# A change to a kernel

A Trainium2 kernel in raw Bass. Each change is traced through the code before it is run; then its result is given, and at the end why.

## The inputs

From the reference program:

~~~python
kernel_name = 'mk_conv_attn_hybrid_d2_conv_nchw768_r2_216f9c'
~~~

The reference program's inputs, by name, type and shape:

~~~text
x: float32 [8, 384, 32, 32]
L0_conv_proj_w: float32 [384, 384, 3, 3]
L0_conv_proj_b: float32 [384]
L0_conv_off_w: float32 [18, 384, 3, 3]
L0_conv_off_b: float32 [18]
L0_conv_mask_w: float32 [9, 384, 3, 3]
L0_conv_mask_b: float32 [9]
L0_conv_gamma: float32 [384]
L0_conv_beta: float32 [384]
L1_attn_w_qkv: float32 [384, 1152]
L1_attn_w_ln: float32 [384]
L1_attn_w_proj: float32 [384, 384]
L1_ffn_Wq: float32 [384, 384]
L1_ffn_bq: float32 [384]
L1_ffn_Wk: float32 [384, 384]
L1_ffn_bk: float32 [384]
L1_ffn_Wv: float32 [384, 384]
L1_ffn_bv: float32 [384]
L1_ffn_Wr: float32 [384, 12]
L1_ffn_br: float32 [12]
L1_ffn_Wo: float32 [384, 384]
L1_ffn_bo: float32 [384]
L1_ffn_ln_g: float32 [384]
L1_ffn_ln_b: float32 [384]
~~~

## The kernel

This version passes the check below. Parts that the changes do not touch are left out, as marked.

~~~python
from contextlib import ExitStack
import numpy as np
import concourse.bass as bass
from concourse import mybir
from concourse.alu_op_type import AluOpType as ALU
ACT = mybir.ActivationFunctionType
AX = mybir.AxisListType
F32 = mybir.dt.float32
BF16 = mybir.dt.bfloat16
U32 = mybir.dt.uint32
P = 128
BATCH, C, SIDE = 8, 384, 32
PIX = SIDE * SIDE
CH = C // P
TAPS = 9
TILES = PIX // P
BLOCKS = BATCH * TILES
GROUP = 4
# ... lines 19 to 24 left out
LEAD = SIDE + 1
IMG_ROWS = PIX + LEAD
HEADS, HD = 12, 32
KEPT = 6
# ... lines 29 to 50 left out
    before = np.arange(HEADS)[None, :] < np.arange(HEADS)[:, None]
# ... lines 52 to 54 left out
        "before": np.tile(before.astype(f), (P, 1, 1)),
# ... lines 56 to 63 left out
class Chain:
    def __init__(self, eng, sem, base):
        self.eng, self.sem, self.base, self.n = eng, sem, base, 0
    def step(self, ins, apart=False):
        self.n += 1
        ins.then_inc(self.sem, 1)
        self.eng.wait_ge(self.sem, self.base + self.n)
        if apart:
            self.eng.nop(nofuse=True)
def build(nc, io):
# ... lines 74 to 77 left out
    with ExitStack() as whole:
        def sem(name):
            return whole.enter_context(nc.semaphore(name))
        def sb(stack, name, shape, dt=F32):
            return stack.enter_context(nc.sbuf_tensor(name, [P] + shape, dt))
        def bank(stack, name, dt=F32, width=512):
            return stack.enter_context(nc.psum_tensor(name, [P, width], dt))
        ident = sb(whole, "ident", [P])
        neg_half = sb(whole, "neg_half", [BLOCKS])
        token_stats = sb(whole, "token_stats", [BLOCKS, 2])
        token_rstd = sb(whole, "token_rstd", [BLOCKS])
# ... lines 89 to 99 left out
def offsets_and_table(nc, io, sem, sb, bank, x_img, table, ident, tap_index, corner_w, neg_half, y):
    NOUT = 3 * TAPS
    with ExitStack() as mem:
# ... lines 103 to 107 left out
        tok = [sb(mem, f"a_tok{u}", [TILES, C]) for u in range(2)]
# ... lines 109 to 118 left out
        rstd = sb(mem, "a_rstd", [CH])
        shift = sb(mem, "a_shift", [CH])
# ... lines 121 to 124 left out
        base = sb(mem, "a_base", [TILES, 2 * TAPS])
# ... lines 126 to 156 left out
        with nc.Block() as block:
            @block.sync
            def _(sp):
# ... lines 160 to 171 left out
                for s, d in enumerate(CORNER_SHIFT):
                    for first, many in ((0, LEAD - d), (LEAD - d + PIX, d)):
                        if many:
                            sp.dma_start(img_rows[first:first + many, :, s * C:(s + 1) * C],
                                         tok[0][0:many]).then_inc(gaps_filled, 16)
                def turn(j, u, more):
# ... lines 178 to 180 left out
                    for s, d in enumerate(CORNER_SHIFT):
                        first = (2 * j + u) * IMG_ROWS + LEAD - d
                        dst = table[bass.ds(first, PIX), s * C:(s + 1) * C].rearrange("(t p) c -> p t c", p=P)
                        sp.dma_start(dst, tok[u][:]).then_inc(table_written[u], 16)
# ... lines 185 to 192 left out
            def _(pool):
                nc.gpsimd.memset(tok[0][:], 0.0).then_inc(cleared, 1)
                nc.gpsimd.memset(neg_half[:], -0.5).then_inc(cleared, 1)
# ... lines 196 to 199 left out
                with pool.Fori(0, BATCH) as n:
                    pool.wait_ge(var_ready, n + 1)
                    nc.gpsimd.tensor_tensor(rstd[:], gvar[:], neg_half[:, 0:CH], ALU.pow).then_inc(rstd_ready, 1)
            @block.vector
            def _(dve):
# ... lines 205 to 211 left out
                def front(j, u):
# ... lines 213 to 224 left out
                    nc.vector.tensor_tensor(stat[:, :, 1], stat[:, :, 1], mv[:, :, 1], ALU.add).then_inc(stats_ready, 1)
# ... lines 226 to 229 left out
                    nc.vector.tensor_scalar(gvar[:], gvar[:], 1e-5, None, ALU.add).then_inc(var_ready, 1)
# ... lines 231 to 233 left out
                    nc.vector.scalar_tensor_tensor(norm_shift[u][:], gstat[:, :, 0], -1.0, rstd[:], ALU.mult,
                                                   ALU.mult).then_inc(norm_ready, 1)
                    assert c.n == 7
                def back(j, u):
# ... lines 238 to 240 left out
                    for i in range(TILES):
                        dve.wait_ge(tp_ready, TILES * n + i + 1)
                        nc.vector.tensor_copy(tok[u][:, i], tps[i % 2][:, 0:C]).then_inc(tp_free, 1)
# ... lines 244 to 272 left out
                    for g in range(2):
                        for a in range(2):
                            for b in range(2):
                                rows = slice(g * GROUP, (g + 1) * GROUP)
# ... lines 277 to 291 left out
            def _(act):
                act.wait_ge(cleared, 5)
                def front(j, u):
# ... lines 295 to 297 left out
                    for o in range(CH):
                        img = x_in[u][:, o].rearrange("p (h w) -> p h w", w=SIDE)
                        for dx in range(3):
                            to, fro, width = max(0, 1 - dx), max(0, dx - 1), SIDE - abs(dx - 1)
                            last = nc.scalar.activation(
                                xpad[u][:, dx, o, 1:1 + SIDE, to:to + width], img[:, :, fro:fro + width], ACT.Identity,
                                bias=norm_shift[u][:, o:o + 1], scale=norm_scale[u][:, o:o + 1])
# ... lines 305 to 359 left out
def deform_conv(nc, io, sem, sb, bank, table, ident, tap_index, corner_w, y, conv_stats):
    STEPS = 2 * TAPS
    TURN = STEPS * GROUP
    SLOTS = 4
    with ExitStack() as mem:
# ... lines 365 to 386 left out
        with nc.Block() as block:
# ... lines 388 to 406 left out
            def _(dve):
# ... lines 408 to 427 left out
                with dve.Fori(0, BATCH) as n:
                    for t in range(TURN):
                        s, i = divmod(t, GROUP)
                        g, k = divmod(s, TAPS)
                        if t % (TURN // 2) == 0:
                            dve.wait_ge(mixed, TURN * n + t + 1)
                            nc.vector.tensor_copy(index[1 - g][:], tap_index[:, bass.ds(2 * n + g + 1, 1)]).then_inc(
                                index_ready, 1)
                            nc.vector.tensor_copy(weight[:], corner_w[:, bass.ds(2 * n + g, 1)]).then_inc(gchain, 1)
# ... lines 437 to 451 left out
            def _(act):
                with act.Fori(0, BATCH) as n:
                    for t in range(TURN):
                        s, i = divmod(t, GROUP)
                        if i == 0:
                            act.wait_ge(sampled_free, STEPS * n + s + 1)
# ... lines 458 to 465 left out
            def _(pe):
                pe.wait_ge(consts, 32)
                def product(n, s):
# ... lines 469 to 471 left out
                    pe.wait_ge(evacuated, GROUP * (STEPS * n + s + 1))
# ... lines 473 to 496 left out
def batch_norm_gelu(nc, io, sem, sb, bank, x_img, ident, neg_half, y, conv_stats, token_stats, token_rstd):
    WIDE = GROUP * P
    with ExitStack() as mem:
# ... lines 500 to 505 left out
        rstd = sb(mem, "c_rstd", [CH])
        scale = sb(mem, "c_scale", [CH])
        shift = sb(mem, "c_shift", [CH])
        tst = sb(mem, "c_tst", [GROUP, 6])
        tmv = sb(mem, "c_tmv", [GROUP, 2])
# ... lines 511 to 526 left out
        with nc.Block() as block:
# ... lines 528 to 536 left out
            def _(pool):
                pool.wait_ge(var_ready, 1)
                nc.gpsimd.tensor_tensor(rstd[:], var[:], neg_half[:, 0:CH], ALU.pow).then_inc(rstd_ready, 1)
                with pool.Fori(0, BATCH) as n:
                    for u in range(2):
                        pool.wait_ge(act_ready, 2 * n + u + 1)
                        pool.wait_ge(x_loaded[u], 16 * (n + 1))
                        nc.gpsimd.tensor_tensor(x_in[u][:], x_in[u][:], act_out[u][:], ALU.add).then_inc(summed, 1)
                pool.wait_ge(token_var, 1)
                nc.gpsimd.tensor_tensor(token_rstd[:], tvar[:], neg_half[:], ALU.pow).then_inc(token_done, 1)
            @block.vector
            def _(dve):
# ... lines 549 to 556 left out
                nc.vector.tensor_scalar(var[:], mv[:, :, 1], 1e-5, None, ALU.add).then_inc(var_ready, 1)
# ... lines 558 to 560 left out
                nc.vector.tensor_tensor(shift[:], beta[:], shift[:], ALU.subtract).then_inc(coef_ready, 1)
                with dve.Fori(0, BATCH) as n:
                    for u in range(2):
                        for i in range(GROUP):
                            count = TILES * n + u * GROUP + i
                            blk = bass.ds(count, 1)
                            c = Chain(dve, lchain, 3 * count)
                            dve.wait_ge(transposed, count + 1)
# ... lines 569 to 575 left out
                nc.vector.tensor_scalar(tvar[:], token_stats[:, :, 1], 1e-5, None, ALU.add).then_inc(token_var, 1)
            @block.scalar
            def _(act):
                act.wait_ge(coef_ready, 1)
                with act.Fori(0, BATCH) as n:
                    for u in range(2):
                        act.wait_ge(summed, 2 * n + u + 1)
                        act.nop(nofuse=True)
                        for o in range(CH):
                            last = nc.scalar.activation(
                                act_out[u][:, o].rearrange("p (b q) -> p b q", q=P),
                                y[:, bass.ds(TILES * n + u * GROUP, GROUP), o], ACT.Gelu,
                                bias=shift[:, o:o + 1], scale=scale[:, o:o + 1])
                        last.then_inc(act_ready, 1)
            @block.tensor
            def _(pe):
                with pe.Fori(0, BATCH) as n:
                    for u in range(2):
                        pe.wait_ge(summed, 2 * n + u + 3)
                        for i in range(GROUP):
                            count = TILES * n + u * GROUP + i
                            pe.wait_ge(tps_free, count + 1)
# ... lines 598 to 601 left out
def block_attention(nc, io, sem, sb, bank, ident, neg_half, y, tokens, token_stats, token_rstd):
    SCALE = 1.0 / float(np.sqrt(np.float32(HD)))
    with ExitStack() as mem:
# ... lines 605 to 633 left out
        tmv = sb(mem, "d_tmv", [1, 2])
# ... lines 635 to 639 left out
        h_ready = sem("d_h_ready")
# ... lines 641 to 668 left out
        with nc.Block() as block:
            @block.sync
            def _(sp):
# ... lines 672 to 677 left out
                with sp.Fori(0, BLOCKS) as n:
                    sp.wait_ge(out_done, n + 2)
                    sp.dma_start(tokens[n], y[:, bass.ds(n, 1)].rearrange("p n o q -> p (n o q)")).then_inc(stored, 16)
                sp.wait_ge(stored, 16 * BLOCKS)
            @block.gpsimd
            def _(pool):
                pool.wait_ge(consts, 16 * CONSTS)
                nc.gpsimd.tensor_tensor(rot_a[:], rot_a[:], w_ln[:, 0], ALU.mult).then_inc(tables, 1)
                nc.gpsimd.tensor_tensor(rot_b[:], rot_b[:], w_ln[:, 1], ALU.mult).then_inc(tables, 1)
# ... lines 687 to 689 left out
                with pool.Fori(0, BLOCKS) as n:
                    pool.wait_ge(ms_ready, n + 1)
                    nc.gpsimd.tensor_tensor(rqk[:], ms[:], neg_half[:, 0:2], ALU.pow).then_inc(rqk_ready, 1)
                    for w in range(2):
                        pool.wait_ge(parts, 2 * n + w + 1)
                        nc.gpsimd.tensor_tensor(qk[:, w], part_a[:, w], part_b[:, w], ALU.add).then_inc(rotated, 1)
                pool.wait_ge(token_var, 1)
                nc.gpsimd.tensor_tensor(token_rstd[:], tvar[:], neg_half[:], ALU.pow).then_inc(token_done, 1)
            @block.vector
            def _(dve):
# ... lines 700 to 704 left out
                def front_norm(n):
                    blk = bass.ds(n, 1)
                    dve.wait_ge(qkt_ready, n + 1)
                    nc.vector.tensor_scalar(h[:], y[:, blk].rearrange("p n o q -> p (n o q)"),
                                            token_stats[:, blk, 0], token_rstd[:, blk], ALU.subtract,
                                            ALU.mult).then_inc(h_ready, 1)
                def front_rotate(n):
                    dve.wait_ge(squared, n + 1)
                    nc.vector.tensor_scalar(ms[:], ssq[:], 1.0 / C, 1e-6, ALU.mult, ALU.add).then_inc(ms_ready, 1)
# ... lines 714 to 725 left out
                def back_top(n):
# ... lines 727 to 732 left out
                    nc.vector.tensor_scalar(neg_top[:], top[:], -SCALE, None, ALU.mult).then_inc(top_ready, 1)
                def back_rest(n):
                    blk = bass.ds(n, 1)
# ... lines 736 to 740 left out
                    nc.vector.reciprocal(inv[:], psum[:]).then_inc(bchain, 1)
# ... lines 742 to 744 left out
                    nc.vector.tensor_tensor(mixed[:].rearrange(hd, d=HD), b_s[3][:, 0:C].rearrange(hd, d=HD),
                                            inv[:].unsqueeze(2).to_broadcast([P, HEADS, HD]),
                                            ALU.mult).then_inc(mixed_ready, 1)
                    dve.wait_ge(out_psum, n + 1)
                    tok = y[:, blk].rearrange("p n o q -> p (n o q)")
                    nc.vector.tensor_tensor(tok, tok, b_s[1][:, 0:C], ALU.add).then_inc(bchain, 1)
# ... lines 751 to 765 left out
                nc.vector.tensor_scalar(tvar[:], token_stats[:, :, 1], 1e-5, None, ALU.add).then_inc(token_var, 1)
            @block.scalar
            def _(act):
# ... lines 769 to 784 left out
                def back_exp(n):
                    act.wait_ge(top_ready, n + 1)
                    for head in range(HEADS):
                        c, r = divmod(head, 4)
                        last = nc.scalar.activation(prob[:, head], b_s[r][:, c * P:(c + 1) * P], ACT.Exp,
                                                    bias=neg_top[:, head:head + 1], scale=SCALE,
# ... lines 791 to 815 left out
            def _(pe):
# ... lines 817 to 821 left out
                def front_h(n):
                    pe.wait_ge(h_ready, n + 1)
# ... lines 824 to 838 left out
                def back_scores(n, u):
                    pe.wait_ge(qkt_ready, n + 2)
                    pe.wait_ge(out_done, n + 1)
                    for c in range(CH):
                        for r in range(4):
                            rows = slice(HD * r, HD * (r + 1))
# ... lines 845 to 889 left out
def head_attention(nc, io, sem, sb, bank, out_img, tokens, ident, neg_half, token_stats, token_rstd):
# ... lines 891 to 893 left out
    SCALE = 1.0 / float(np.sqrt(np.float32(HD)))
    HALF = PIX // 2
    STEPS = TILES
    LAST = BATCH - 1
    STACKS = 3
    UNITS = 2 * STEPS
    F32R = mybir.dt.float32r
    NEXT_TILES = [[0], [1, 2], [3], [4], [5], [6], [7], []]
    ROW_STEP = [4, 7]
    PREP = [("w", 0), ("w", 1), ("w", 2), ("bias", 0), ("w", 3), ("wbv", 4), ("v", 0), ("v", 1),
# ... lines 904 to 922 stand in the diff
    class Fills:
        def __init__(self, n, tail, prep):
            if n is None:
                self.base = 0
            elif tail:
                self.base = 2 * PREPS + BOTH * (n - 1)
                if isinstance(n, int) and n == BATCH:
                    self.base += TAILS - BOTH
            else:
                self.base = PREPS
            self.order = ordered(tail, prep)
        def of(self, fill):
            return self.base + self.order.index(fill) + 1
    with ExitStack() as mem:
# ... lines 937 to 942 left out
        rows = sb(mem, "e_rows", [3, C])
        slot_of = sb(mem, "e_slot_of", [WIDE])
        head_of = sb(mem, "e_head_of", [CH, HEADS])
        before = sb(mem, "e_before", [HEADS, HEADS])
# ... lines 947 to 952 stand in the diff
        mean_b = sb(mem, "e_mean_b", [CH, P])
        logit = sb(mem, "e_logit", [HEADS])
        beats = sb(mem, "e_beats", [HEADS, HEADS])
        ties = sb(mem, "e_ties", [HEADS, HEADS])
# ... lines 957 to 963 left out
        bias = [sb(mem, f"e_bias{u}", [KEPT]) for u in range(2)]
        bv_kept = sb(mem, "e_bv_kept", [WIDE])
        v = [sb(mem, f"e_v{u}", [TILES, KEPT, 2 * HD]) for u in range(2)]
        high = sb(mem, "e_high", [HALF], F32R)
        low = sb(mem, "e_low", [HALF], F32R)
        stack = [sb(mem, f"e_stack{i}", [2, PIX], F32R) for i in range(STACKS)]
        part_top = sb(mem, "e_part_top", [TILES, 2])
        top = sb(mem, "e_top", [TILES])
        prob = [sb(mem, f"e_prob{i}", [HALF]) for i in range(4)]
        den = sb(mem, "e_den", [HALF])
        ctx = [sb(mem, f"e_ctx{u}", [SIDES, PIX]) for u in range(2)]
# ... lines 975 to 980 stand in the diff
        tmv = [sb(mem, f"e_tmv{i}", [2]) for i in range(2)]
        zvar = [sb(mem, f"e_zvar{i}", [1]) for i in range(2)]
        zrstd = [sb(mem, f"e_zrstd{i}", [1]) for i in range(2)]
        fin = [sb(mem, f"e_fin{i}", [CH, P]) for i in range(2)]
        b_next = [bank(mem, f"e_next{f}") for f in range(2)]
        b_s = [bank(mem, f"e_s{f}") for f in range(2)]
        b_acc = [bank(mem, f"e_acc{i}") for i in range(2)]
        b_x = bank(mem, "e_x")
        b_z = bank(mem, "e_z")
# ... lines 990 to 996 stand in the diff
        mean_ready = sem("e_mean_ready")
        select_ready = sem("e_select_ready")
        qk_psum = sem("e_qk_psum")
        high_ready = sem("e_high_ready")
        split_done = sem("e_split_done")
        stacked = [sem(f"e_stacked{i}") for i in range(STACKS)]
# ... lines 1003 to 1008 left out
        prob_ready = sem("e_prob_ready")
        prob_used = sem("e_prob_used")
        den_ready = sem("e_den_ready")
# ... lines 1012 to 1026 stand in the diff
        STACK_DMA = 16 * 12
        img_tokens = tokens.rearrange("(b t) p c -> b p t c", t=TILES)
        def head(n, s):
            return KEPT * n + s
        def stacked_count(n, s):
            return STACK_DMA * (2 * n + s // STACKS + 1)
        def turns(eng, turn):
            turn(0, 0, tail=False)
# ... lines 1035 to 1037 left out
            turn(LAST, 1, prep=False)
        with nc.Block() as block:
            @block.sync
            def _(sp):
                def load_image(n):
                    sp.dma_start(tok[:], img_tokens[n]).then_inc(tok_loaded, 16)
                def stack_up(n, s):
                    g, k = head(n, s), s % STACKS
                    sp.wait_ge(split_done, g + 1)
                    sp.nop(nofuse=True)
                    if not isinstance(g, int) or g >= STACKS:
                        sp.wait_ge(s_psum, UNITS * (g - STACKS + 1))
                        sp.nop(nofuse=True)
                    for w, order in enumerate(((high, high, low), (high, low, high))):
                        for at, src in enumerate(order):
                            for f in range(2):
                                part = slice(HD * (2 * w + f), HD * (2 * w + f + 1))
                                sp.dma_start(
                                    stack[k][HD * at:HD * (at + 1), w, f * HALF:(f + 1) * HALF].bitcast(F32),
                                    src[part].bitcast(F32)).then_inc(stacked[k], 16)
                def load_tile(n, k):
                    sp.wait_ge(z_ready, TILES * n + k + 1)
                    sp.nop(nofuse=True)
                    sp.dma_start(t_tok[k % 2][:], img_tokens[n, :, k]).then_inc(t_tok_loaded[k % 2], 16)
                def store(n, k):
                    sp.wait_ge(fin_ready, TILES * n + k + 1)
                    sp.nop(nofuse=True)
# ... lines 1065 to 1081 stand in the diff
                            load_image(n + 2)
                for dst, name in ((w_t, "w_t"), (w_o, "w_o"), (w_r, "w_r"), (b_r, "b_r"), (b_qk, "b_qk"), (b_v, "b_v"),
                                  (rows, "rows"), (slot_of, "slot_of"), (head_of, "head_of"), (before, "before")):
                    sp.dma_start(dst[:], io[name]).then_inc(consts, 16)
                load_image(0)
                sp.wait_ge(h_ready, TILES)
                load_image(1)
                stack_up(0, 0)
                stack_up(0, 1)
                turn(0, tail=False)
                with sp.Fori(1, LAST - 1) as n:
                    turn(n)
                turn(LAST - 1, load=False)
                turn(LAST, prep=False, load=False)
                for k in range(TILES):
                    load_tile(LAST, k)
                    if k:
                        store(LAST, k - 1)
                store(LAST, TILES - 1)
                for i in range(2):
                    sp.wait_ge(written[i], 16 * (BLOCKS // 2 + 1))
            @block.gpsimd
# ... lines 1104 to 1170 stand in the diff
                dve.sem_inc(part_ready, 2)
                dve.sem_inc(prob_ready, 2)
                dve.sem_inc(prob_used, 4)
                dve.sem_inc(acc_free, 2)
                dve.sem_inc(z_ready, 2)
# ... lines 1176 to 1186 stand in the diff
                    c.step(nc.vector.tensor_tensor(logit[:], b_z[:, 0:HEADS], b_r[:], ALU.add))
                    dve.sem_inc(z_free, 1)
                    square = [P, HEADS, HEADS]
                    mine = logit[:].unsqueeze(2).to_broadcast(square)
# ... lines 1191 to 1193 left out
                    c.step(nc.vector.tensor_tensor(ties[:], ties[:], before[:], ALU.mult))
                    c.step(nc.vector.tensor_tensor(beats[:], beats[:], ties[:], ALU.add))
                    c.step(nc.vector.reduce_sum(rank[:], beats[:], AX.X))
                    c.step(nc.vector.tensor_scalar(keep[:], rank[:], KEPT - 0.5, None, ALU.is_lt))
                    c.step(nc.vector.tensor_tensor(keep[:], keep[:], logit[:], ALU.add))
# ... lines 1199 to 1211 left out
                def mean(n, u, count):
                    dve.wait_ge(z_free, count.of(("h", TILES - 1)) + 1)
                    nc.vector.reduce_sum(mean_h[:], h_t[u][:], AX.X).then_inc(rchain, 1)
                    dve.wait_ge(rchain, n + 1)
                    nc.vector.tensor_scalar(mean_b[:], mean_h[:].unsqueeze(2).to_broadcast([P, CH, P]), 1.0 / PIX, None,
                                            ALU.mult).then_inc(mean_ready, 1)
                def take(n, u, fill, count):
                    kind, k = fill
                    if kind == "bias":
                        dve.wait_ge(z_full, count.of(fill))
                        for w in range(2):
                            part = slice(2 * HD * w, 2 * HD * (w + 1))
# ... lines 1224 to 1226 left out
                    elif kind == "v":
                        dve.wait_ge(z_full, count.of(fill))
                        nc.vector.tensor_tensor(
                            v[u][:, 2 * k:2 * k + 2, :, 0:HD],
                            b_z[:, 0:2 * WIDE].rearrange("p (t s d) -> p t s d", t=2, d=HD),
                            bv_kept[:].rearrange("p (s d) -> p s d", d=HD).unsqueeze(1).to_broadcast([P, 2, KEPT, HD]),
                            ALU.add).then_inc(z_free, 1)
                    elif kind == "logit":
                        router(n, count)
                    elif kind == "out":
                        i = k % 2
                        dve.wait_ge(hb_ready, TILES * n + k + 1)
                        dve.wait_ge(z_full, count.of(fill))
                        c = Chain(dve, tchain, 3 * (TILES * n + k))
                        c.step(nc.vector.tensor_tensor(z[i][:], b_z[:, 0:C], hb[i][:], ALU.add))
                        dve.sem_inc(z_free, 1)
# ... lines 1243 to 1248 stand in the diff
                    nc.vector.scalar_tensor_tensor(low[:], b_x[:], bias[u][:, s:s + 1], high[:], ALU.add,
                                                   ALU.subtract).then_inc(split_done, 1)
                def maxima(n, s, t):
                    g = head(n, s)
                    if t % 4 == 0:
                        half = t // 4
                        if s or not isinstance(n, int) or n:
# ... lines 1256 to 1260 left out
                def join(n, s, half):
                    g = head(n, s)
                    dve.wait_ge(part_ready, UNITS * g + 8 * (half + 1) + 2)
                    part = slice(4 * half, 4 * half + 4)
# ... lines 1265 to 1275 stand in the diff
                        part = slice(2 * HD * f, 2 * HD * f + HD)
                        last = nc.vector.tensor_tensor(ctx[u][to, s // 3, f * HALF:(f + 1) * HALF],
                                                       b_acc[s % 2][part], den[part], ALU.mult)
                    last.then_inc(acc_free, 1)
                def turn(n, u, tail=True, prep=True):
                    count = Fills(n, tail, prep)
                    for s in range(KEPT):
                        for c in range(STEPS):
                            if s + 1 < KEPT or prep:
                                at = (n, s + 1) if s + 1 < KEPT else (n + 1, 0)
                                for t in NEXT_TILES[c]:
                                    maxima(*at, t)
                                if c in ROW_STEP:
                                    join(*at, ROW_STEP.index(c))
                            if c == 0 and s + 2 < KEPT:
# ... lines 1291 to 1300 stand in the diff
                            if prep and s == 1 and c == 0:
                                mean(n + 1, 1 - u, count)
                first = Fills(None, False, True)
                for f in first.order:
                    if f[0] == "logit":
                        mean(0, 0, first)
                    take(0, 0, f, first)
# ... lines 1308 to 1311 left out
                        join(0, 0, t // 4)
                split(0, 1, 0)
                turns(dve, turn)
                divide(LAST, KEPT - 1, 1)
# ... lines 1316 to 1321 stand in the diff
                    kind, k = fill
                    if kind in ("h", "w", "wbv", "wo", "turned"):
                        act.wait_ge(z_full, count.of(fill))
                    if kind == "h":
                        nc.scalar.activation(h_t[u][:, :, k * P:(k + 1) * P],
                                             b_z[:, 0:C].rearrange("p (o q) -> p o q", q=P), ACT.Copy).then_inc(z_free, 1)
                    elif kind == "w":
# ... lines 1329 to 1331 left out
                    elif kind == "wbv":
                        nc.scalar.activation(w_kept[u][:, 2 * k], b_z[:, 0:WIDE], ACT.Copy)
                        nc.scalar.activation(bv_kept[:], b_z[:, WIDE:2 * WIDE], ACT.Copy).then_inc(z_free, 1)
                    elif kind == "wo":
                        nc.scalar.activation(wo_kept[u][0:LOT, k], b_z[0:LOT, 0:C], ACT.Copy).then_inc(z_free, 1)
                    elif kind == "turned":
                        act.wait_ge(written[k % 2], 16 * (TILES // 2 * n + k // 2 + 1))
                        nc.scalar.activation(fin[k % 2][:], b_z[:, 0:C].rearrange("p (o q) -> p o q", q=P),
# ... lines 1340 to 1345 stand in the diff
                    if s:
                        act.wait_ge(stacked[(s - 1) % STACKS], stacked_count(n, s - 1))
                    elif not isinstance(n, int) or n:
                        act.wait_ge(stacked[(KEPT - 1) % STACKS], stacked_count(n - 1, KEPT - 1))
                    nc.scalar.activation(high[:], b_x[:], ACT.Identity, bias=bias[u][:, s:s + 1]).then_inc(high_ready, 1)
                def row(n, s, half):
                    g = head(n, s)
                    act.wait_ge(row_psum, 2 * g + half + 1)
                    nc.scalar.activation(stack[s % STACKS][96:97, 0, half * HALF:(half + 1) * HALF], b_x[96:97],
                                         ACT.Copy).then_inc(row_ready, 1)
                def exponentials(n, s, c):
                    for f in range(2):
# ... lines 1358 to 1360 left out
                        nc.scalar.activation(prob[(2 * c + f) % 4][:], b_s[f][:], ACT.Exp, scale=SCALE).then_inc(
                            prob_ready, 1)
                def denominators(n, s):
# ... lines 1364 to 1366 left out
                    for f in range(2):
                        last = nc.scalar.activation(den[2 * HD * f:2 * HD * f + HD],
                                                    b_acc[s % 2][2 * HD * f + HD:2 * HD * (f + 1)], ACT.Copy)
                    last.then_inc(den_ready, 1)
                def turn(n, u, tail=True, prep=True):
                    count = Fills(n, tail, prep)
                    for s in range(KEPT):
                        for c in range(STEPS):
                            if c == 0 and s + 2 < KEPT:
                                project(n, s + 2, u)
                            elif c == 0 and prep:
                                project(n + 1, s + 2 - KEPT, 1 - u)
                            if c == 1 and s:
# ... lines 1380 to 1396 stand in the diff
                    row(0, 0, half)
                project(0, 1, 0)
# ... lines 1399 to 1410 stand in the diff
                    if kind == "h":
                        pe.wait_ge(h_ready, TILES * n + k + 1)
                        for o in range(CH):
                            last = nc.tensor.transpose(b_z[:, o * P:(o + 1) * P], h[k % 2][:, o * P:(o + 1) * P], ident[:])
                    elif kind == "logit":
# ... lines 1416 to 1419 left out
                    elif kind in ("w", "wbv"):
# ... lines 1421 to 1449 left out
                    elif kind == "out":
                        if k == 0:
                            pe.wait_ge(acc_free, KEPT * (n + 1) + 2)
# ... lines 1453 to 1455 left out
                    elif kind == "turned":
                        pe.wait_ge(z_ready, TILES * n + k + 3)
                        for o in range(CH):
                            last = nc.tensor.transpose(b_z[:, o * P:(o + 1) * P], z[k % 2][:, o * P:(o + 1) * P], ident[:])
                    last.then_inc(z_full, 1)
# ... lines 1461 to 1473 left out
                def next_scores(n, s, t):
# ... lines 1475 to 1477 left out
                    for f in range(2):
                        i = UNITS * g + 2 * t + f
                        pe.wait_ge(part_ready, i + 1)
                        nc.tensor.matmul(b_next[f][:], stack[k][0:96, 0, t * P:(t + 1) * P],
                                         stack[k][0:96, 1, f * HALF:(f + 1) * HALF], start=True, stop=True).then_inc(
                            next_psum, 1)
                def rows_of(n, s, half, first=False):
                    g = head(n, s)
                    pe.wait_ge(top_ready, 2 * g + half + 1)
                    pe.wait_ge(split_done, g + 1 if first else g + 2)
# ... lines 1488 to 1494 left out
                def scores(n, s, c):
                    k = s % STACKS
                    for f in range(2):
                        i = UNITS * head(n, s) + 2 * c + f
                        pe.wait_ge(prob_ready, i + 1)
                        nc.tensor.matmul(b_s[f][:], stack[k][0:97, 1, c * P:(c + 1) * P],
                                         stack[k][0:97, 0, f * HALF:(f + 1) * HALF], start=True, stop=True).then_inc(
# ... lines 1502 to 1512 left out
                def turn(n, u, tail=True, prep=True):
                    count = Fills(n, tail, prep)
                    for s in range(KEPT):
                        following = (n, s + 1) if s + 1 < KEPT else (n + 1, 0)
                        for c in range(STEPS):
# ... lines 1518 to 1530 left out
                            elif c == 0:
                                pe.wait_ge(row_ready, 2 * (head(n, s) + 1))
# ... lines 1533 to 1538 left out
                first = Fills(None, False, True)
# ... lines 1540 to 1552 left out
def kernel(**inputs):
# ... lines 1554 to 1585 left out
    arrays["rows"] = _np.tile(_np.stack([a["L1_ffn_bo"], a["L1_ffn_ln_g"], a["L1_ffn_ln_b"]]), (P, 1, 1))
# ... lines 1587 to 1597 left out
~~~

## The check

Each version is built for the chip and then run in the instruction-level simulator with its race detector on. The run must end, and the outputs must be finite and agree with the reference within bounds. A version can fail by a data race, a semaphore race, a deadlock, NaN or inf, wrong values, a read of memory that it has not written, or a refusal by the build. The simulator fills memory that was never written with NaN and refuses most reads of bytes that still belong to an earlier tile. The race detector takes semaphore waits and drains, with what follows from them, as order. Queue order serves between TensorE's matmuls and transposes, except in the row-tile case below; on another engine it does not order a compute instruction's write after an earlier compute instruction's read, whatever the distance. It also counts as data races, when nothing orders them, two engines on one PSUM bank and 32-partition quadrant, reads included; two matmuls from different row tiles of one tiling mode into one bank and quadrant; and two Pool instructions in which different Q7 cores both read or both write the same 16 partitions, the cores being counted from each operand's start partition. A wait on an engine's compute instruction covers its earlier compute instructions. Most reads of SBUF or PSUM bytes last written under another tensor's name are refused, padding included.

## Change 1, to the kernel above

~~~diff
--- before.py
+++ after.py
@@ -904,19 +904,22 @@
             ("v", 2), ("v", 3), ("wo", 0), ("wo", 1)]
     def fills(s, c, tail, prep):
         out = []
-        if tail and c in (0, 4):
-            k = 2 * (s - 1) + c // 4 - 1
+        if tail and c in (0, 4) and 1 <= s <= 4:
+            out.append(("out", 2 * (s - 1) + c // 4))
+        if tail and c in (3, 7):
+            k = 2 * (s - 1) + (c + 1) // 4 - 2
             if 0 <= k < TILES:
                 out.append(("turned", k))
-        if tail and c in (1, 5) and 1 <= s <= 4:
-            out.append(("out", 2 * (s - 1) + c // 4))
         if prep and s == 0:
             out.append(("h", c))
-        if prep and s == 1 and c == 3:
+        if prep and s == 1 and c == 5:
             out.append(("logit", 0))
-        if prep and 2 <= s <= 4 and c % 4 >= 2:
-            out.append(PREP[4 * (s - 2) + 2 * (c // 4) + c % 4 - 2])
+        if prep and 2 <= s <= 4 and c % 4 in (1, 2):
+            out.append(PREP[4 * (s - 2) + 2 * (c // 4) + c % 4 - 1])
         return out
+    def residual_of(s, c):
+        k = 2 * s if c == 7 else 2 * s - 1
+        return k if c in (3, 7) and 0 <= k < TILES else None
     def ordered(tail, prep):
         return [f for s in range(KEPT) for c in range(STEPS) for f in fills(s, c, tail, prep)]
     PREPS, BOTH, TAILS = (len(ordered(*kind)) for kind in ((False, True), (True, True), (True, False)))
@@ -947,6 +950,8 @@
         tok = sb(mem, "e_tok", [TILES, C])
         img_mean = sb(mem, "e_img_mean", [TILES])
         img_rstd = sb(mem, "e_img_rstd", [TILES])
+        img_shift = sb(mem, "e_img_shift", [TILES])
+        minus_one = sb(mem, "e_minus_one", [HALF])
         h = [sb(mem, f"e_h{t}", [C]) for t in range(2)]
         h_t = [sb(mem, f"e_h_t{u}", [CH, PIX]) for u in range(2)]
         mean_h = sb(mem, "e_mean_h", [CH])
@@ -975,6 +980,7 @@
         t_tok = [sb(mem, f"e_t_tok{i}", [C]) for i in range(2)]
         t_mean = sb(mem, "e_t_mean", [TILES])
         t_rstd = sb(mem, "e_t_rstd", [TILES])
+        t_shift = sb(mem, "e_t_shift", [TILES])
         hb = [sb(mem, f"e_hb{i}", [C]) for i in range(2)]
         z = [sb(mem, f"e_z{i}", [C]) for i in range(2)]
         tst = sb(mem, "e_tst", [6])
@@ -990,7 +996,7 @@
         consts = sem("e_consts")
         ones_set = sem("e_ones_set")
         tok_loaded = sem("e_tok_loaded")
-        stats_copied = sem("e_stats_copied")
+        img_stats = sem("e_img_stats")
         h_ready = sem("e_h_ready")
         z_full = sem("e_z_full")
         z_free = sem("e_z_free")
@@ -1012,15 +1018,17 @@
         inverted = sem("e_inverted")
         acc_free = sem("e_acc_free")
         t_tok_loaded = [sem(f"e_t_tok_loaded{i}") for i in range(2)]
-        t_stats_copied = sem("e_t_stats_copied")
+        t_stats = sem("e_t_stats")
+        residual_made = sem("e_residual_made")
         hb_ready = sem("e_hb_ready")
         zvar_ready = sem("e_zvar_ready")
+        zrstd_ready = sem("e_zrstd_ready")
+        znorm_ready = sem("e_znorm_ready")
         z_ready = sem("e_z_ready")
         fin_ready = sem("e_fin_ready")
         written = [sem(f"e_written{i}") for i in range(2)]
         pchain = sem("e_pchain")
         tchain = sem("e_tchain")
-        hchain = sem("e_hchain")
         zchain = sem("e_zchain")
         rchain = sem("e_rchain")
         CONSTS = 10
@@ -1065,17 +1073,19 @@
                     sp.dma_start(out_img[n, :, :, k * P:(k + 1) * P], fin[k % 2][:]).then_inc(written[k % 2], 16)
                 def turn(n, tail=True, prep=True, load=True):
                     for s in range(KEPT):
-                        if s + 2 < KEPT or prep:
-                            stack_up(n if s + 2 < KEPT else n + 1, (s + 2) % KEPT)
                         if tail and s == 0:
                             load_tile(n - 1, 0)
                             load_tile(n - 1, 1)
-                        if tail and s:
-                            for k in (2 * s - 3, 2 * s - 2):
-                                if 0 <= k < TILES - 2:
-                                    load_tile(n - 1, k + 2)
-                                if 0 <= k < TILES:
-                                    store(n - 1, k)
+                        if tail and 2 <= s <= 4:
+                            load_tile(n - 1, 2 * s - 1)
+                        if s + 2 < KEPT or prep:
+                            stack_up(n if s + 2 < KEPT else n + 1, (s + 2) % KEPT)
+                        if tail and s >= 2:
+                            store(n - 1, 2 * s - 3)
+                        if tail and 1 <= s <= 3:
+                            load_tile(n - 1, 2 * s)
+                        if tail and 1 <= s <= 4:
+                            store(n - 1, 2 * s - 2)
                         if load and s == 1:
                             sp.wait_ge(h_ready, TILES * (n + 2))
                             sp.nop(nofuse=True)
@@ -1104,67 +1114,70 @@
             def _(pool):
                 for u in range(2):
                     nc.gpsimd.memset(v[u][:], 1.0).then_inc(ones_set, 1)
-                def normalise(n, u, t, z_of):
-                    if t == 0:
-                        pool.wait_ge(tok_loaded, 16 * (n + 1))
-                        pool.nop(nofuse=True)
-                        blk = bass.ds(TILES * n, TILES)
-                        if not isinstance(n, int) or n:
-                            pool.wait_ge(h_ready, TILES * n)
-                            pool.nop(nofuse=True)
-                        nc.gpsimd.tensor_copy(img_mean[:], token_stats[:, blk, 0]).then_inc(stats_copied, 1)
-                        nc.gpsimd.tensor_copy(img_rstd[:], token_rstd[:, blk]).then_inc(stats_copied, 1)
-                        pool.wait_ge(stats_copied, 2 * n + 2)
-                    if z_of is not None:
-                        pool.wait_ge(z_full, z_of)
+                def statistics(n, counter, mean, rstd, shift):
+                    blk = bass.ds(TILES * n, TILES)
+                    c = Chain(pool, counter, 4 * n)
                     pool.nop(nofuse=True)
-                    nc.gpsimd.tensor_scalar(h[t % 2][:], tok[:, t], img_mean[:, t:t + 1], img_rstd[:, t:t + 1],
-                                            ALU.subtract, ALU.mult).then_inc(h_ready, 1)
-                def residual(n, k):
-                    if k == 0:
-                        blk = bass.ds(TILES * n, TILES)
-                        pool.wait_ge(z_ready, TILES * n + 2)
-                        pool.nop(nofuse=True)
-                        nc.gpsimd.tensor_copy(t_mean[:], token_stats[:, blk, 0]).then_inc(t_stats_copied, 1)
-                        nc.gpsimd.tensor_copy(t_rstd[:], token_rstd[:, blk]).then_inc(t_stats_copied, 1)
-                        pool.wait_ge(t_stats_copied, 2 * n + 2)
-                    i = k % 2
-                    pool.wait_ge(t_tok_loaded[i], 16 * (TILES // 2 * n + k // 2 + 1))
-                    pool.nop(nofuse=True)
-                    nc.gpsimd.tensor_scalar(hb[i][:], t_tok[i][:], t_mean[:, k:k + 1], t_rstd[:, k:k + 1],
-                                            ALU.subtract, ALU.mult).then_inc(hchain, 1)
-                    pool.wait_ge(hchain, TILES * n + k + 1)
-                    nc.gpsimd.tensor_tensor(hb[i][:], hb[i][:], rows[:, 0], ALU.add).then_inc(hb_ready, 1)
+                    c.step(nc.gpsimd.tensor_copy(mean[:], token_stats[:, blk, 0]), apart=True)
+                    c.step(nc.gpsimd.tensor_copy(rstd[:], token_rstd[:, blk]))
+                    c.step(nc.gpsimd.tensor_tensor(shift[:], mean[:], rstd[:], ALU.mult))
+                    nc.gpsimd.tensor_tensor(shift[:], shift[:], minus_one[:, 0:TILES], ALU.mult).then_inc(counter, 1)
+                def image_statistics(n):
+                    if not isinstance(n, int) or n:
+                        pool.wait_ge(h_ready, TILES * n)
+                    statistics(n, img_stats, img_mean, img_rstd, img_shift)
+                def tail_statistics(n):
+                    if not isinstance(n, int) or n:
+                        pool.wait_ge(residual_made, TILES * n)
+                    statistics(n, t_stats, t_mean, t_rstd, t_shift)
+                def add_bias(n, k):
+                    pool.wait_ge(residual_made, TILES * n + k + 1)
+                    nc.gpsimd.tensor_tensor(hb[k % 2][:], hb[k % 2][:], rows[:, 0], ALU.add).then_inc(hb_ready, 1)
+                def root(n, k):
+                    pool.wait_ge(zvar_ready, TILES * n + k + 1)
+                    nc.gpsimd.tensor_tensor(zrstd[k % 2][:], zvar[k % 2][:], neg_half[:, 0:1], ALU.pow).then_inc(
+                        zrstd_ready, 1)
                 def finish(n, k):
                     i = k % 2
-                    c = Chain(pool, zchain, 4 * (TILES * n + k))
-                    pool.wait_ge(zvar_ready, TILES * n + k + 1)
-                    c.step(nc.gpsimd.tensor_tensor(zrstd[i][:], zvar[i][:], neg_half[:, 0:1], ALU.pow), apart=True)
-                    c.step(nc.gpsimd.tensor_scalar(z[i][:], z[i][:], tmv[i][:, 0:1], zrstd[i][:], ALU.subtract, ALU.mult))
+                    c = Chain(pool, zchain, 2 * (TILES * n + k))
+                    pool.wait_ge(znorm_ready, TILES * n + k + 1)
                     c.step(nc.gpsimd.tensor_tensor(z[i][:], z[i][:], rows[:, 1], ALU.mult))
                     c.step(nc.gpsimd.tensor_tensor(z[i][:], z[i][:], rows[:, 2], ALU.add))
                     nc.gpsimd.tensor_tensor(z[i][:], z[i][:], t_tok[i][:], ALU.add).then_inc(z_ready, 1)
+                def invert(n, s):
+                    pool.wait_ge(den_ready, head(n, s) + 1)
+                    nc.gpsimd.tensor_tensor(den[0:96], den[0:96], minus_one[0:96], ALU.pow).then_inc(inverted, 1)
                 def turn(n, u, tail=True, prep=True):
-                    count = Fills(n, tail, prep)
                     if prep:
-                        for t in range(TILES):
-                            normalise(n + 1, 1 - u, t, count.of(("h", t - 2)) if t >= 2 else count.base)
+                        image_statistics(n + 1)
                     if tail:
-                        residual(n - 1, 0)
-                        for k in range(TILES):
-                            if k + 1 < TILES:
-                                residual(n - 1, k + 1)
-                            finish(n - 1, k)
+                        tail_statistics(n - 1)
+                    for s in range(KEPT):
+                        for c in range(STEPS):
+                            if c == 1 and s:
+                                invert(n, s - 1)
+                            elif c == 1 and tail:
+                                invert(n - 1, KEPT - 1)
+                            if tail and 1 <= s <= 4 and c in (0, 4):
+                                root(n - 1, 2 * (s - 1) + c // 4)
+                            if tail and 1 <= s <= 4 and c in (1, 5):
+                                finish(n - 1, 2 * (s - 1) + c // 4)
+                            if tail and residual_of(s, c) is not None:
+                                add_bias(n - 1, residual_of(s, c))
+                nc.gpsimd.memset(minus_one[:], -1.0).then_inc(ones_set, 1)
+                nc.gpsimd.memset(den[:], 1.0).then_inc(ones_set, 1)
+                pool.wait_ge(ones_set, 4)
                 pool.wait_ge(consts, 16 * CONSTS)
-                first = Fills(None, False, True)
-                for t in range(TILES):
-                    normalise(0, 0, t, first.of(("h", t - 2)) if t >= 2 else None)
+                image_statistics(0)
                 turns(pool, turn)
-                residual(LAST, 0)
+                invert(LAST, KEPT - 1)
+                tail_statistics(LAST)
+                add_bias(LAST, 0)
                 for k in range(TILES):
+                    root(LAST, k)
+                    finish(LAST, k)
                     if k + 1 < TILES:
-                        residual(LAST, k + 1)
-                    finish(LAST, k)
+                        add_bias(LAST, k + 1)
             @block.vector
             def _(dve):
                 dve.sem_inc(z_free, 1)
@@ -1176,11 +1189,11 @@
                 for i in range(2):
                     dve.sem_inc(written[i], 16)
                 dve.wait_ge(consts, 16 * CONSTS)
-                dve.wait_ge(ones_set, 2)
+                dve.wait_ge(ones_set, 4)
                 for i in range(STACKS):
                     nc.vector.tensor_scalar(stack[i][96:97, 1], v[0][96:97].rearrange("p t k d -> p (t k d)")[:, 0:PIX],
                                             -1.0, None, ALU.mult).then_inc(ones_set, 1)
-                dve.wait_ge(ones_set, 2 + STACKS)
+                dve.wait_ge(ones_set, 4 + STACKS)
                 def router(n, count):
                     c = Chain(dve, pchain, 11 * n)
                     dve.wait_ge(z_full, count.of(("logit", 0)))
@@ -1243,6 +1256,11 @@
                         c.step(nc.vector.bn_stats(tst[:], z[i][:]), apart=True)
                         c.step(nc.vector.bn_aggr(tmv[i][:], tst[:]))
                         nc.vector.tensor_scalar(zvar[i][:], tmv[i][:, 1:2], 1e-12, None, ALU.add).then_inc(zvar_ready, 1)
+                def norm(n, k):
+                    i = k % 2
+                    dve.wait_ge(zrstd_ready, TILES * n + k + 1)
+                    nc.vector.tensor_scalar(z[i][:], z[i][:], tmv[i][:, 0:1], zrstd[i][:], ALU.subtract,
+                                            ALU.mult).then_inc(znorm_ready, 1)
                 def split(n, s, u):
                     g = head(n, s)
                     dve.wait_ge(high_ready, g + 1)
@@ -1265,11 +1283,6 @@
                     nc.vector.reduce_max(top[:, part], part_top[:, part], AX.X).then_inc(top_ready, 1)
                 def divide(n, s, u):
                     g = head(n, s)
-                    dve.wait_ge(den_ready, g + 1)
-                    for f in range(2):
-                        part = slice(2 * HD * f, 2 * HD * f + HD)
-                        last = nc.vector.reciprocal(den[part], den[part])
-                    last.then_inc(inverted, 1)
                     dve.wait_ge(inverted, g + 1)
                     to = slice(HD * (s % 3), HD * (s % 3 + 1))
                     for f in range(2):
@@ -1291,10 +1304,12 @@
                                 split(n, s + 2, u)
                             elif c == 0 and prep:
                                 split(n + 1, s + 2 - KEPT, 1 - u)
-                            if c == 1 and s:
+                            if c == 2 and s:
                                 divide(n, s - 1, u)
-                            elif c == 1 and tail:
+                            elif c == 2 and tail:
                                 divide(n - 1, KEPT - 1, 1 - u)
+                            if tail and 1 <= s <= 4 and c in (1, 5):
+                                norm(n - 1, 2 * (s - 1) + c // 4)
                             for f in fills(s, c, tail, prep):
                                 of_before = f[0] in ("out", "turned")
                                 take(n - 1 if of_before else n + 1, 1 - u, f, count)
@@ -1316,6 +1331,8 @@
                 last = Fills(BATCH, True, False)
                 for f in last.order:
                     take(LAST, 1, f, last)
+                    if f[0] == "out":
+                        norm(LAST, f[1])
             @block.scalar
             def _(act):
                 def take(n, u, fill, count):
@@ -1340,6 +1357,21 @@
                                              ACT.Copy).then_inc(fin_ready, 1)
                         act.wait_ge(fin_ready, TILES * n + k + 1)
                         act.sem_inc(z_free, 1)
+                def normalise(n, t, z_of):
+                    if t == 0:
+                        act.wait_ge(tok_loaded, 16 * (n + 1))
+                        act.wait_ge(img_stats, 4 * (n + 1))
+                    if z_of is not None:
+                        act.wait_ge(z_full, z_of)
+                    nc.scalar.activation(h[t % 2][:], tok[:, t], ACT.Identity, bias=img_shift[:, t:t + 1],
+                                         scale=img_rstd[:, t:t + 1]).then_inc(h_ready, 1)
+                def residual(n, k):
+                    i = k % 2
+                    act.wait_ge(t_stats, 4 * (n + 1))
+                    act.wait_ge(t_tok_loaded[i], 16 * (TILES // 2 * n + k // 2 + 1))
+                    act.wait_ge(z_ready, TILES * n + k + 1)
+                    nc.scalar.activation(hb[i][:], t_tok[i][:], ACT.Identity, bias=t_shift[:, k:k + 1],
+                                         scale=t_rstd[:, k:k + 1]).then_inc(residual_made, 1)
                 def project(n, s, u):
                     g = head(n, s)
                     act.wait_ge(qk_psum, g + 1)
@@ -1380,17 +1412,25 @@
                                 denominators(n, s - 1)
                             elif c == 1 and tail:
                                 denominators(n - 1, KEPT - 1)
+                            if prep and s == 0:
+                                normalise(n + 1, c, count.of(("h", c - 2)) if c >= 2 else count.base)
                             exponentials(n, s, c)
                             for f in fills(s, c, tail, prep):
                                 of_before = f[0] in ("out", "turned")
                                 take(n - 1 if of_before else n + 1, 1 - u, f, count)
+                            if tail and residual_of(s, c) is not None:
+                                residual(n - 1, residual_of(s, c))
                             if c in ROW_STEP and s + 1 < KEPT:
                                 row(n, s + 1, ROW_STEP.index(c))
                             elif c in ROW_STEP and prep:
                                 row(n + 1, 0, ROW_STEP.index(c))
                 act.wait_ge(consts, 16 * CONSTS)
                 first = Fills(None, False, True)
+                normalise(0, 0, None)
                 for f in first.order:
+                    if f[0] == "h" and f[1] + 1 < TILES:
+                        t = f[1] + 1
+                        normalise(0, t, first.of(("h", t - 2)) if t >= 2 else None)
                     take(0, 0, f, first)
                 project(0, 0, 0)
                 for half in range(2):
@@ -1399,12 +1439,15 @@
                 turns(act, turn)
                 denominators(LAST, KEPT - 1)
                 last = Fills(BATCH, True, False)
+                residual(LAST, 0)
                 for f in last.order:
                     take(LAST, 1, f, last)
+                    if f[0] == "out" and f[1] + 1 < TILES:
+                        residual(LAST, f[1] + 1)
             @block.tensor
             def _(pe):
                 pe.wait_ge(consts, 16 * CONSTS)
-                pe.wait_ge(ones_set, 2 + STACKS)
+                pe.wait_ge(ones_set, 4 + STACKS)
                 def fill(n, u, what, count):
                     kind, k = what
                     pe.wait_ge(z_free, count.of(what))
~~~

### Trace

1. Hunks in order.
- `fills`: "out" moves to c 0/4, "turned" to c 3/7, logit to (1,5), PREP to c%4 in (1,2); `residual_of` is new.
- Buffers: `img_shift`, `minus_one` (2048 bytes), `t_shift`.
- Semaphores: `img_stats`, `t_stats`, `residual_made`, `zrstd_ready`, `znorm_ready`; `hchain` goes.
- SP `turn`: loads and stores are reordered. The SP tail after `turn(LAST...)` is untouched.
- Pool: statistics, `add_bias`, `root`, `finish`, `invert`; memsets of `minus_one` and `den`.
- DVE: `ones_set` becomes 4; `norm` is added; the reciprocal leaves `divide`, which moves to c==2.
- ACT: `normalise` and `residual` arrive, in the turn, the prologue and the tail.
- PE: `ones_set` 4 + STACKS.

2. Schedule by hand. "out" k = 2(s-1)+c//4 gives (1,0)→0, (1,4)→1, (2,0)→2 up to (4,4)→7. "turned" k at c=3 is 2s-3 and at c=7 is 2s-2: (1,7)→0, (2,3)→1, (2,7)→2, up to (5,3)→7. Residuals: (0,7)→0, (1,3)→1, (1,7)→2, up to (4,3)→7. PREP indices run 0..11 with c = 1,2,5,6. Every item occurs once and no (s,c) holds two fills.

3. Does wo of the next image overwrite `wo_kept[1-u]` while "out" reads it? The last out is at (4,4) and wo 0 at (4,5). ACT waits `z_full` of the wo fill, which is a later TensorE result than the out matmuls. Closed by that wait. Bias is PREP[3] at (2,6), before `project(n + 1, 0, ...)` at (4,0).

4. `ones_set`: Pool gives 2 + 2, DVE waits 4, then adds 3 and waits 7; PE waits 7. Pool's wait of 4 can be met only by its own four, since DVE adds only after seeing 4. `den[0:96]` includes rows 32..63, which ACT does not write in `denominators`; the memset to 1.0 covers them, and 1 to the power -1 stays 1. Both Pool operands are in SBUF and start at partition 0.

5. `statistics`: the Chain base is 4n, with three steps and a last increment, hence 4n+4, which `act.wait_ge(img_stats, 4 * (n + 1))` matches. Overwriting `img_rstd` and `img_shift` for image m waits `h_ready` 8m, so ACT's reads are over. The tail form uses `residual_made` 8n in the same way. `shift` reads `mean` and `rstd` after their waits.

6. Normalisation chain. DVE "out" writes z, then bn_stats, bn_aggr and zvar. Pool `root` waits `zvar_ready`, DVE `norm` waits `zrstd_ready`, Pool `finish` waits `znorm_ready`. `zchain` base 2(TILES*n+k) matches two steps. Reuse at k+2: turned k precedes out k+2 in the fill list ((1,7) before (2,0), (2,3) before (2,4)), so `z_full` orders the z overwrite. `hb[i]` is rewritten only after `act.wait_ge(z_ready, TILES * n + k + 1)`; with the priming of 2 that means finish k-2 is over.

7. `divide` at c==2: `inverted` g+1 follows `den_ready` g+1. PE's out 0 waits `acc_free` KEPT*(n+1)+2, and `divide(n-1, 5)` at (0,2) comes before (1,0) on DVE. ACT's wait before rewriting `den` stands in left-out lines 1364 to 1366. These printed links close.

8. SP inside a turn, image m = n-1. s=0: load 0, load 1, stack. s=1: stack, load 2, store 0. s=2: load 3, stack, store 1, load 4, store 2. Does ACT's residual 2 at (1,7) get its tile? Load 2 is issued ahead of store 0, waits only for finish 0 (Pool at (1,1)), and ACT takes turned 0 at (1,7) before residual 2 anyway. Residual 4 at (2,7) needs load 4, behind store 1, which needs turned 1 at (2,3). Residual 7 at (4,3) needs load 7, behind store 4, which needs turned 4 at (3,7). All precede. `project(n, 5)` at (3,0) needs stack 4, behind store 0 and load 3, whose finish 1 is at (1,5). The turn is free of a cycle in the printed lines.

9. The tail is not a turn, so it needs its own walk. SP there runs:
`load_tile(LAST, k)` then `if k: store(LAST, k - 1)`.
The sequence is load 0, load 1, store 0, load 2, store 1, load 3. With LAST = 7, store 0 waits `fin_ready` 8*7+0+1 = 57.

10. ACT in the tail: `residual(LAST, 0)`, then over `last.order`, with `residual(LAST, f[1] + 1)` after each out. From step 2 the order with prep False is out 0, out 1, turned 0, out 2, turned 1, out 3 and so on. ACT therefore issues residual 0, residual 1 (after out 0), residual 2 (after out 1), and only then turned 0.

11. Can residual 2 proceed? It waits `t_tok_loaded[0]` at 16*(4*7 + 1 + 1) = 480. Before LAST the even tiles of seven images give 16*28 = 448; load 0 of LAST makes 464. Only load 2 brings 480. Is the semaphore primed? The DVE priming list names `z_free`, `part_ready`, `prob_ready`, `prob_used`, `acc_free`, `z_ready` and `written`; `t_tok_loaded` is absent, and residual 0's wait of 464 agrees with no priming.

12. Can SP reach load 2? It stands at store 0, waiting for `fin_ready` 57. Earlier images give 56 and `fin_ready` is not primed either. The 57th increment is the activation of turned 0, behind residual 2 in ACT's stream. So SP waits for ACT's turned 0, ACT waits for SP's load 2. `z_ready` 59 for residual 2 can be met by finish 0, so it is not the blocker. No other engine increments either semaphore. The cycle does not depend on timing.

13. Was the cycle there before? The old tile read sat on Pool in `residual`, so ACT could do turned 0 without tile 2. Moving the read onto ACT before turned 0 closes the loop; the SP turn puts load 2 ahead of store 0, while the tail puts store 0 ahead of load 2.

14. Remaining places. ACT's prologue: normalise t waits for `("h", t - 2)`, and the loop issues it after take t-2, so it closes. In the DVE tail, `norm` follows each out and Pool root k precedes finish k. Engine operands are legal: ACT's bias and scale are [128,1] SBUF pointers, as the Trainium skill's ScalarE page allows. SBUF growth is little more than 2 KiB, and the full total cannot be formed from the printed lines.

15. Weighing: no race or bad value was found in the turns, so the first fault expected is the SP/ACT cycle in the tail of the last image, certain on every schedule. The forecast is a deadlock.

Verdict before the run: it deadlocks (chance of passing: 3 in 100).

### Result

The version deadlocked.

~~~text
DeadlockException: Deadlock detected!
simulate(): machine quiescent with 25 timeline(s) still parked — deadlock:
  core 0 I-10473: parked on SemWait { wait: SyncWait { sync_type: semaphore, id: 213, ant_name: Some("e_hb_ready"), wait_mode: sem_ge_imm, wait_value: Some(59), wait_reg: None }, receive_overhead_ns: 11 }
  core 0 I-13143: parked on SemWait { wait: SyncWait { sync_type: semaphore, id: 209, ant_name: Some("e_t_tok_loaded0"), wait_mode: sem_ge_imm, wait_value: Some(480), wait_reg: None }, receive_overhead_ns: 4 }
  core 0 I-17842: parked on SemWait { wait: SyncWait { sync_type: semaphore, id: 189, ant_name: Some("e_z_free"), wait_mode: sem_ge_imm, wait_value: Some(284), wait_reg: None }, receive_overhead_ns: 29 }
  core 0 I-7346: parked on SemWait { wait: SyncWait { sync_type: semaphore, id: 218, ant_name: Some("e_fin_ready"), wait_mode: sem_ge_imm, wait_value: Some(57), wait_reg: None }, receive_overhead_ns: 0 }
  core 0 I-8034: parked on SemWait { wait: SyncWait { sync_type: semaphore, id: 212, ant_name: Some("e_residual_made"), wait_mode: sem_ge_imm, wait_value: Some(59), wait_reg: None }, receive_overhead_ns: 35 }
[cut]
~~~

## Trying a fix

Step 12 found it: `e_fin_ready` 57 is SP's store 0, and `e_t_tok_loaded0` 480 is ACT's residual 2. `e_residual_made` 59 and `e_hb_ready` 59 are Pool and DVE behind it. The cut message leaves `e_z_free` 284, likely PE's. Load k+2 has to precede store k.

~~~diff
--- before.py
+++ after.py
@@ -1106,6 +1106,7 @@
                 for k in range(TILES):
                     load_tile(LAST, k)
-                    if k:
-                        store(LAST, k - 1)
+                    if k >= 2:
+                        store(LAST, k - 2)
+                store(LAST, TILES - 2)
                 store(LAST, TILES - 1)
                 for i in range(2):
~~~

SP now issues load 2 before store 0, and so on up to load 7 before store 5, then stores 6 and 7. Load k+2 waits only for finish k, which needs no store, while ACT issues residual k+2 right before turned k. All eight stores remain, so the final `written` count is unchanged. Overwriting `t_tok` is still guarded by `z_ready`. The risk left is a race that the deadlock hid, or a fault in the left-out lines. Chance of passing: 87 in 100.

The patched version passed the check.

The run confirms that the new tail order ends the deadlock and that the order it hid passes; it was not run on a chip. The patch cures the fault and keeps the whole change. It gives up issuing store k ahead of load k+2. The forecast's "which needs no store" is false from finish 4 on: out 4 follows turned 2, which waits for store 0. That store is issued before load 3, so nothing closes. No other printed place holds load k+2 behind store k.

## Why change 1 failed

Each engine meets its waits in program order, so a DMA behind a blocked wait is never issued. The message shows it: SP is parked at `e_fin_ready` 57, and load 2 stands behind that wait. The old tail was protected because Pool did the tile wait in `residual`, which left ACT free to take turned 0 after finish 0. The same waits would hang a chip (not run); the Trainium skill's page on debugging hangs lists an unsatisfiable set of waits as a cause.

The trace in hindsight. The forecast of the trace was right. Steps 9 to 12 decided it and hold: the SP tail order, ACT's residual 2 ahead of turned 0, and both counts. Step 8 is borne out too, as the run got through the turns and parked in the last tail. Step 7 left ACT's wait before rewriting `den` to left-out lines; the patched version, which leaves those lines alone, passed. Step 14's space total could not be formed, and the build went through.

To carry over. When a wait on a DMA-loaded tile moves to another engine, walk the drain code after the loop separately from the steady turn, and check that the engine which issues the DMAs does not hold that load behind any wait, such as a store's, that needs the waiting engine's later work.
